# A change to a kernel

A Trainium2 kernel in raw Bass. Each change is traced through the code before it is run; then its result is given, and at the end why.

## The inputs

From the reference program:

~~~python
kernel_name = 'mk_decoder_postln_d2_seqx_r4_29bf66'
~~~

The reference program's inputs, by name, type and shape:

~~~text
x: float32 [16, 256, 256]
ctx_1024: float32 [16, 256, 256]
L0_attn_w_q: float32 [16, 16]
L0_attn_b_q: float32 [16, 16]
L0_attn_w_k: float32 [16, 16]
L0_attn_b_k: float32 [16, 16]
L0_attn_v_w: float32 [256, 256]
L0_attn_out_w: float32 [256, 256]
L0_xattn_w_proj: float32 [256, 256]
L0_xattn_b_proj: float32 [256]
L0_ffn_w_gate: float32 [768, 256]
L0_ffn_w_up: float32 [768, 256]
L0_ffn_w_down: float32 [256, 768]
L1_attn_W_qkv: float32 [256, 768]
L1_attn_b_qkv: float32 [768]
L1_xattn_Wq: float32 [256, 256]
L1_xattn_Wkv: float32 [256, 32]
L1_xattn_Wo: float32 [256, 256]
L1_ffn_w1: float32 [1024, 256]
L1_ffn_b1: float32 [1024]
L1_ffn_w2: float32 [256, 1024]
L1_ffn_b2: float32 [256]
L1_ffn_gamma: float32 [256]
L1_ffn_beta: float32 [256]
~~~

## The kernel

This version passes the check below. Parts that the changes do not touch are left out, as marked.

~~~python
import itertools
from contextlib import ExitStack
import concourse.bass as bass
from concourse import mybir
F32 = mybir.dt.float32
BF16 = mybir.dt.bfloat16
I16 = mybir.dt.int16
U16 = mybir.dt.uint16
I32 = mybir.dt.int32
ALU = mybir.AluOpType
ACT = mybir.ActivationFunctionType
AXX = mybir.AxisListType.X
P = 128
B, S, D = 16, 256, 256
H, DH = 16, 16
NT = S // P
DT = D // P
QUADS = H // 4
LN_EPS = 1e-5
def wait(eng, sem, value):
    if isinstance(value, int) and value <= 0:
        return
    eng.wait_ge(sem, value)
# ... lines 24 to 65 left out
def in_range(n):
    return not isinstance(n, int) or 0 <= n < B
# ... lines 68 to 87 left out
    return in_range(u) and not (name in ("xT", "cT") and u < TURNED_BEFORE[kind])
def plain_head(i):
    return 4 * (i // 4) + (i + 2) % 4
def bank_order(order):
    ring = Ring(8)
    for kind, n in order:
        for quarter in range(4 if n is not None else 0):
            for k in (2 * quarter, 2 * quarter + 1):
                for h in (2 * k, 2 * k + 1):
                    if in_range(n):
                        ring.add((kind, "scores", n * H + h))
                for i in (2 * k, 2 * k + 1):
                    if in_range(n + AHEAD):
                        ring.add((kind, "plain", (n + AHEAD) * H + i))
# ... lines 102 to 108 left out
class Stage:
    def __init__(self, kind, exp_done, max_taken, made, moved, normed):
        self.kind = kind
        self.exp_done, self.max_taken, self.made, self.moved, self.normed = exp_done, max_taken, made, moved, normed
    def wait_taken(self, pe, name, number):
        if name == "scores":
            pe.wait_ge(self.exp_done, number + 1)
# ... lines 116 to 119 left out
def attentions(nc, held, sems, order, x_all, consts, inputs, turned_dram, x_peaks=None):
    ring = bank_order(order)
    with ExitStack() as stack:
        banks = [stack.enter_context(nc.psum_tensor(f"{order[0][0]}_bank{i}", [P, 2 * S], F32)) for i in range(ring.size)]
        shapes = {"probs": [P, 2, H // 2, 2 * S], "heads_t": [P, 2, QUADS, S], "z": [P, 2, NT, D]}
        tiles = {name: stack.enter_context(nc.sbuf_tensor(f"{order[0][0]}_{name}", shape, F32)) for name, shape in shapes.items()}
        stages, last = {}, None
        for kind, (ctx_dram, weights) in inputs.items():
            last = attention(nc, kind, stack, held, sems, ring, stages, banks, tiles, x_all, consts, ctx_dram, weights, turned_dram, x_peaks, last)
# ... lines 129 to 155 left out
def attention(nc, kind, stack, held, sems, ring, stages, banks, tiles, x_all, consts, ctx_dram, weights, turned_dram, x_peaks, earlier):
    ident = consts["ident"]
# ... lines 158 to 162 left out
    def sb(name, shape, dt=F32):
        return stack.enter_context(nc.sbuf_tensor(f"{kind}_{name}", shape, dt))
    def sem(name):
        sems.append(held.enter_context(nc.semaphore(f"{kind}_{name}")))
        return sems[-1]
    def dram(name, shape):
        return nc.dram_tensor(f"{kind}_{name}", shape, F32, kind="Internal").ap()
    probs, heads_t, z = tiles["probs"], tiles["heads_t"], tiles["z"]
# ... lines 171 to 176 left out
    v_ones = sb("v_ones", [P, 4 if shared else 3, NT, 1 if shared else H, 32])
    neg_max = sb("neg_max", [P, 2, H, NT])
    max_blocks = sb("max_blocks", [P, 2, 32])
    max_dram = dram("max", [B, H, S])
    stats = sb("stats", [P, NT, 6])
    mean_var = sb("mean_var", [P, 2, NT, 2])
    var_eps = sb("var_eps", [P, NT])
    rstd = sb("rstd", [P, NT])
# ... lines 185 to 197 left out
    if own:
        qk_t = sb("qk_t", [P, 2, 2 * DT, S])
        by_head = nc.dram_tensor("by_head", [B, H, S, DH], F32, kind="Internal").ap()
# ... lines 201 to 203 left out
        row_sum = sb("row_sum", [P, NT, H])
        heads = sb("heads", [P, NT, D])
    else:
        heads_dram = dram("heads", [B, QUADS, P, S])
        recip_dram = dram("recip", [B, H, S])
# ... lines 209 to 219 left out
    weights_in, set_up, ones_ready, rows_set, v_set = (sem(name) for name in ("weights_in", "set_up", "ones_ready", "rows_set", "v_set"))
# ... lines 221 to 227 left out
    scores_ready, exp_done = sem("scores_ready"), sem("exp_done")
# ... lines 229 to 235 left out
    base_ready, rstd_ready, normed = sem("base_ready"), sem("rstd_ready"), sem("normed")
    def bank(name, number):
        return banks[ring.bank((kind, name, number))]
    def x_rows(u):
        return x_all[:, u * NT:u * NT + NT, :]
# ... lines 241 to 243 left out
    stage = Stage(kind, exp_done, max_taken, made, moved, normed)
    def sync(sp):
        def load_weights():
            for name, t in w_sb.items():
                sp.dma_start(t[:, :, :], weights[name].rearrange("(t p) n -> p t n", p=P)).then_inc(weights_in, 16)
            if own:
                for c in range(2 * DT):
                    sp.dma_start(b_qk[:, c:c + 1], weights["b_qk"].rearrange("(c p a) -> c p a", p=P, a=1)[c]).then_inc(weights_in, 16)
                sp.dma_start(b_v[:, :], weights["b_v"].rearrange("(a n) -> a n", a=1).broadcast_to([P, D])).then_inc(weights_in, 16)
            if cross:
                sp.dma_start(b_out[:, :], weights["b_out"].rearrange("(a n) -> a n", a=1).broadcast_to([P, D])).then_inc(weights_in, 16)
# ... lines 255 to 293 left out
        def read_rows(u):
            wait(sp, rows_saved, 16 * (u + 1 - E))
            wait(sp, exp_done, H * (u - 3))
# ... lines 297 to 319 left out
        def read_dense(u):
# ... lines 321 to 323 left out
            for t in range(DT):
                hs = slice(8 * t, 8 * t + 8)
                sp.dma_start(heads_d[:, u % 2, t, :], heads_dram[u].rearrange("q (j r) s -> (q j) r s", r=32)[hs, 0:DH, :]).then_inc(dense_in, 16)
                sp.dma_start(recip_d[:, u % 2, t, :], recip_dram[u, hs].unsqueeze(1).broadcast_to([8, DH, S])).then_inc(dense_in, 16)
# ... lines 328 to 374 left out
    def tensor(pe):
# ... lines 376 to 379 left out
        def pair(n, k):
            u = n + AHEAD
            now, ahead = in_range(n), in_range(u)
            if now:
                if k == 0:
                    pe.wait_ge(max_in, 16 * (n + 1))
                wait_free("scores", n * H + 2 * k)
                wait_free("scores", n * H + 2 * k + 1)
            if ahead:
# ... lines 389 to 392 left out
                wait_free("plain", u * H + 2 * k)
                wait_free("plain", u * H + 2 * k + 1)
            for c in range(NT):
                cols, part = slice(c * S, c * S + S), slice(c * P, c * P + P)
                if now:
                    for h in (2 * k, 2 * k + 1):
                        quad, r = h // 4, 32 * (h % 4)
                        keys = k_rows[r:r + ROWS_IN, n % 4, 0 if shared else quad, :]
                        mm = nc.tensor.matmul(bank("scores", n * H + h)[:, cols], keys[:, part],
                                              q_rows[r:r + ROWS_IN, n % 4, quad, :], start=True, stop=True)
                        if c == NT - 1:
                            mm.then_inc(scores_ready, 1)
                if ahead:
                    for i in (2 * k, 2 * k + 1):
                        h = plain_head(i)
                        quad, r = h // 4, 32 * (h % 4)
                        mm = nc.tensor.matmul(bank("plain", u * H + i)[:, cols],
                                              q_rows[r:r + DH, u % 4, quad, part],
                                              k_rows[r:r + DH, u % 4, 0 if shared else quad, :], start=True, stop=True)
# ... lines 412 to 423 left out
        def values(g, u, half):
            if half == 0:
                pe.wait_ge(v_ready, u + 1)
            pe.wait_ge(exp_done, u * H + 8 * half + 8)
            for quad in (2 * half, 2 * half + 1):
                for kt in range(NT):
                    for j in range(4):
                        h = 4 * quad + j
                        mm = nc.tensor.matmul(g[32 * j:32 * j + 32, (quad % 2) * S:(quad % 2) * S + S],
                                              v_ones[:, u % VS, kt, 0 if shared else h, :],
                                              probs[:, half, h % 8, kt * S:kt * S + S], start=(kt == 0), stop=(kt == NT - 1))
            return mm
        def piece(name, u):
# ... lines 437 to 456 left out
            if name in ("xT", "cT"):
                rows_of = x_rows(u) if name == "xT" else c_stage[:, u % 6, :, :]
# ... lines 459 to 463 left out
            if name in ("back0", "back1"):
                t = int(name[4])
                pe.wait_ge(moved["V1"], u + 1)
                for quad in range(QUADS):
                    mm = nc.tensor.transpose(g[:, quad * P:quad * P + P], tile_cols(heads_t[:, u % 2, quad, :])[:, t], ident[:, :])
# ... lines 469 to 474 left out
        if not shared:
            keep_running(nc, ident, banks[7][:, 0:P], 24)
# ... lines 477 to 484 left out
    def scalar(act):
        def exp(n, h):
            act.wait_ge(scores_ready, n * H + h + 1)
            half = h // 8
            if h % 8 == 0:
                wait(act, made[f"V{half}"], n)
                if earlier is not None and n == 0:
                    act.wait_ge(earlier.made[f"V{half}"], B)
            nc.scalar.activation(probs[:, half, h % 8, :], bank("scores", n * H + h)[:, :], ACT.Exp, scale=exp_scale).then_inc(exp_done, 1)
        def move_values(u, half):
# ... lines 495 to 498 left out
            name = f"V{half}"
# ... lines 500 to 502 left out
            nc.scalar.activation(heads_t[:, u % 2, 2 * half:2 * half + 2, :], bank(name, u)[:, :], ACT.Copy).then_inc(moved[name], 1)
# ... lines 504 to 532 left out
        def move_kv(u):
            act.wait_ge(made["kv"], u + 1)
            wait(act, exp_done, H * (u - 3))
# ... lines 536 to 545 left out
        if shared:
            act.wait_ge(ones_ready, 1)
            act.wait_ge(set_up, 1)
        for n in range(FIRST_STEP, LAST_STEP + 1):
            yield
            for h in range(H):
# ... lines 552 to 574 left out
    def gpsimd(pool):
# ... lines 576 to 580 left out
        def norm(u):
            pool.wait_ge(moments_done, NT * (u + 1))
            nc.gpsimd.tensor_tensor(var_eps[:, :], mean_var[:, u % 2, :, 1], consts["eps"][:, 0:NT], ALU.add).then_inc(rstd_ready, 1)
            pool.wait_ge(rstd_ready, 2 * u + 1)
            nc.gpsimd.tensor_tensor(rstd[:, :], var_eps[:, :], consts["minus_half"][:, 0:NT], ALU.pow).then_inc(rstd_ready, 1)
            if project and u == B - 1:
                return
            pool.wait_ge(rstd_ready, 2 * u + 2)
            for t in range(NT):
                nc.gpsimd.tensor_scalar(x_rows(u)[:, t, :], z[:, u % 2, t, :], mean_var[:, u % 2, t, 0:1], rstd[:, t:t + 1],
                                        ALU.subtract, ALU.mult).then_inc(normed, 1)
        for n in range(FIRST_STEP, LAST_STEP + 1):
            yield
            if cross and in_range(n - 3):
# ... lines 595 to 597 left out
                nc.gpsimd.tensor_tensor(x_bias[:, :, :], x_rows(n - 3), b_out[:, :].unsqueeze(1).broadcast_to([P, NT, D]), ALU.add).then_inc(base_ready, 1)
            if cross and in_range(n + 1):
                u = n + 1
                if u == 0:
                    pool.wait_ge(set_up, 1)
# ... lines 603 to 612 left out
    def vector(dve):
# ... lines 614 to 618 left out
        nc.vector.memset(v_ones[:, :, :, :, DH:DH + 1], 1.0).then_inc(set_up, 1)
        def turn_x(u):
            wait(dve, blocks_saved, 64 * (u - 1))
            if earlier is not None:
                dve.wait_ge(earlier.normed, NT * (u + 1))
            nc.vector.transpose(blocks[:, u % 2, :, :, :].rearrange("p b j t -> p t b j"), x_rows(u).rearrange("p t (b i) -> p t b i", i=32)).then_inc(turned, 1)
        def take_max(u, i):
            if i == 0:
                wait(dve, max_turned, u - 1)
            dve.wait_ge(plain_ready, u * H + i + 1)
            nc.vector.tensor_reduce(neg_max[:, u % 2, plain_head(i), :], bank("plain", u * H + i)[:, :].rearrange("p (t s) -> p t s", t=NT),
                                    AXX, ALU.max, negate=True).then_inc(max_taken, 1)
        def turn_max(u):
            dve.wait_ge(max_taken, u * H + H)
# ... lines 633 to 638 left out
        def normalise(u, t):
# ... lines 640 to 645 left out
            nc.vector.tensor_tensor(heads[:, t, :].rearrange("p (h d) -> p h d", d=DH), v[:, :, 0:DH],
                                    row_sum[:, t, :].unsqueeze(2).broadcast_to([P, H, DH]), ALU.mult).then_inc(moved[name], 1)
        def residual(u):
            wait(dve, normed, NT * (u - 1))
            if earlier is not None and u < 2:
                dve.wait_ge(earlier.normed, NT * B)
            if own:
                dve.wait_ge(gathered, 16 * (u + 1))
                nc.vector.tensor_tensor(z[:, u % 2, :, :], regrouped[:, u % 3, :, :], x_rows(u), ALU.add).then_inc(z_done, 1)
            else:
                base = x_rows(u)
                if cross:
                    dve.wait_ge(base_ready, u + 1)
                    base = x_bias[:, :, :]
                dve.wait_ge(made["out"], u + 1)
                nc.vector.tensor_tensor(z[:, u % 2, :, :], bank("out", u)[:, :].rearrange("p (t d) -> p t d", t=NT), base, ALU.add).then_inc(moved["out"], 1)
        def statistics(u):
# ... lines 663 to 669 left out
            for t in range(NT):
                dve.wait_ge(stats_done, NT * u + t + 1)
                nc.vector.bn_aggr(mean_var[:, u % 2, t, :], stats[:, t, :]).then_inc(moments_done, 1)
        def norm_last():
            u = B - 1
            dve.wait_ge(rstd_ready, 2 * u + 2)
            dve.wait_ge(normed, NT * u)
            for t in range(NT):
                nc.vector.tensor_scalar(x_rows(u)[:, t, :], z[:, u % 2, t, :], mean_var[:, u % 2, t, 0:1], rstd[:, t:t + 1],
                                        ALU.subtract, ALU.mult).then_inc(normed, 1)
        def take_v(u):
            if u == 0:
                dve.wait_ge(weights_in, 16 * LOADS)
                dve.wait_ge(set_up, 1)
            dve.wait_ge(made["v"], u + 1)
            wait(dve, made["V1"], u - 2)
            nc.vector.tensor_tensor(v_ones[:, u % VS, :, :, 0:DH], bank("v", u)[:, :].rearrange("p (t h d) -> p t h d", t=NT, d=DH),
                                    b_v[:, :].rearrange("p (h d) -> p h d", d=DH).unsqueeze(1).broadcast_to([P, NT, H, DH]),
# ... lines 688 to 690 left out
        def see_x(u):
            dve.wait_ge(normed, NT * (u + 1))
            nc.vector.tensor_reduce(x_peaks[:, u:u + 1], x_rows(u).rearrange("p t d -> p (t d)"), AXX, ALU.max, apply_absolute_value=True)
        for n in range(FIRST_STEP, LAST_STEP + 1):
# ... lines 695 to 697 left out
            for i in range(H):
# ... lines 699 to 706 left out
                if project and i == 11 and n - 3 == B - 1:
                    norm_last()
# ... lines 709 to 718 left out
                if cross and i == 13 and n - 3 == B - 1:
                    see_x(n - 3)
                if cross and i == 5 and n - 3 == B - 1:
                    see_x(n - 4)
            if in_range(n + AHEAD):
                turn_max(n + AHEAD)
    stage.sync, stage.tensor, stage.scalar, stage.gpsimd, stage.vector = sync, tensor, scalar, gpsimd, vector
# ... lines 726 to 732 stand in the diff
TILES = CHUNK // P
QMAX = 32767.0
FLOOR = 1e-12
HIDDEN = 768
BLOCK = 32
WIDE = DT * HIDDEN
def phase_attention(nc, held, sems, x_all, consts, x_dram, weights, ffn_weights, ffn_turned, last_weights, last_ready, ctx_dram, turned_dram):
    ident, ident_bf = consts["ident"], consts["ident_bf"]
    FIRST, LAST = -3, B + 2
    PAIRS = H // 2
    W = S + P
    LEAD = {"d0": 3, "d1": 3, "V0": 0, "out": -3, "V1": 0, "v": 1, "xT": 2}
    BANK = {name: i for i, name in enumerate(LEAD)}
    with ExitStack() as stack:
        def sb(name, shape, dt=F32):
            return stack.enter_context(nc.sbuf_tensor(f"phase_{name}", shape, dt))
        def sem(name):
            sems.append(held.enter_context(nc.semaphore(f"phase_{name}")))
            return sems[-1]
# ... lines 752 to 756 left out
        waves = sb("waves", [P, 2, 2, QUADS, S])
        v_ones = sb("v_ones", [P, 2, NT, H, 32])
        probs = sb("probs", [P, 2, H // 2, W])
        heads_t = sb("heads_t", [P, 2, QUADS, S])
        x_t = sb("x_t", [P, 2, DT, S])
        sums, recips = sb("sums", [P, 2, 32]), sb("recips", [P, 2, 32])
        heads_d, recip_d, heads_n = sb("heads_d", [P, 2, DT, S]), sb("recip_d", [P, 2, DT, S]), sb("heads_n", [P, 2, DT, S])
        z = sb("z", [P, 2, NT, D])
        stats = sb("stats", [P, NT, 6])
        mean_var = sb("mean_var", [P, 2, NT, 2])
        var_eps, rstd = sb("var_eps", [P, NT]), sb("rstd", [P, NT])
        w_v, w_out = sb("w_v", [P, DT, D]), sb("w_out", [P, DT, D])
# ... lines 769 to 775 stand in the diff
        w_raw = sb("w_raw", [P, 3, WIDE])
        w_int = sb("w_int", [P, WIDE], I16)
        blk, blk_r = sb("blk", [P, WIDE // BLOCK]), sb("blk_r", [P, WIDE // BLOCK])
        w_last = w_raw[:, :, :].rearrange("p i c -> p (i c)")[:, 0:2 * DT * 4 * D].rearrange("p (i c) -> p i c", i=2)
        EARLY = TURNED_BEFORE["cross"]
        c_stage = theta[:, :, :, :].rearrange("p i q s -> p (i q s)").rearrange("p (u t d) -> p u t d", t=NT, d=D)
        xc_t = phase[:, :, :, :, :].rearrange("p u i q s -> p (u i q s)").rearrange("p (u c s) -> p u c s", c=2 * DT, s=S)
        free = ("d0", "d1", "v", "xT", "V0", "V1", None)
        w_three = sb("w_three", [P, 2, DT * 4 * D], BF16)
        ones = sb("ones", [P, P])
        w_sums, w_size, w_recip = sb("w_sums", [P, 2]), sb("w_size", [P, 2]), sb("w_recip", [P, 2])
        banks = stack.enter_context(nc.psum_tensor("phase_banks", [P, 8, 2 * S], F32))
        weights_in, rates_in, x_in, set_up = sem("weights_in"), sem("rates_in"), sem("x_in"), sem("set_up")
        rates_turned, rates_ready, ahead_ready = sem("rates_turned"), sem("rates_ready"), sem("ahead_ready")
        doubled, rounded, phases_ready, waves_ready = sem("doubled"), sem("rounded"), sem("phases_ready"), sem("waves_ready")
# ... lines 791 to 797 stand in the diff
        recip_saved, dense_in, heads_ready = sem("recip_saved"), sem("dense_in"), sem("heads_ready")
        stats_done, moments_done, rstd_ready, normed = sem("stats_done"), sem("moments_done"), sem("rstd_ready"), sem("normed")
        def x_rows(u):
            return x_all[:, u * NT:u * NT + NT, :]
        block = stack.enter_context(nc.Block())
        @block.sync
        def _(sp):
            def load(u):
                wait(sp, x_in, 16 * u)
                sp.dma_start(x_rows(u), x_dram[u].rearrange("(t p) d -> p t d", p=P)).then_inc(x_in, 16)
# ... lines 808 to 816 left out
            def read_dense(u):
# ... lines 818 to 820 left out
                for t in range(DT):
                    hs = slice(8 * t, 8 * t + 8)
                    sp.dma_start(heads_d[:, u % 2, t, :], heads_dram[u].rearrange("q (j r) s -> (q j) r s", r=32)[hs, 0:DH, :]).then_inc(dense_in, 16)
                    sp.dma_start(recip_d[:, u % 2, t, :], recip_dram[u, hs].unsqueeze(1).broadcast_to([8, DH, S])).then_inc(dense_in, 16)
# ... lines 825 to 861 left out
        def _(pe):
            def scores(n, quad):
                if quad == 0:
                    pe.wait_ge(waves_ready, n + 1)
                if quad >= 2:
                    pe.wait_ge(exp_done, n * PAIRS + 2 * (quad - 2) + 2)
                else:
                    for name in tuple(LEAD)[4 * quad:4 * quad + 4]:
                        wait(pe, moved[name], min(n + LEAD[name], B))
                    if quad == 1:
                        wait(pe, w_moved, 10 if n > 14 else min(n - 1, 9))
# ... lines 873 to 887 stand in the diff
                            h = 4 * quad + j
                            at = (quad % 2) * S
                            mm = nc.tensor.matmul(g[32 * j:32 * j + 32, at + kt * P:at + S], v_ones[:, u % 2, kt, h, :],
                                                  probs[:, half, h % 8, kt * S:(S if kt == 0 else W)], start=(kt == 0), stop=(kt == NT - 1))
                return mm
            def projected(g, lhs, w):
                for t in range(NT):
# ... lines 895 to 897 left out
            def piece(name, n):
                u = n + LEAD[name]
                g = banks[:, BANK[name], :]
                if in_range(n):
                    pe.wait_ge(exp_done, n * PAIRS + 4 + BANK[name] // 2 + 1)
                else:
                    wait(pe, moved[name], u)
                if name in ("d0", "d1"):
                    pe.wait_ge(doubled, u + 1)
                    for half in range(2):
                        quad = 2 * int(name[1]) + half
                        for t in range(NT):
                            mm = nc.tensor.transpose(g[:, half * S + t * P:half * S + t * P + P],
                                                     x_twice[:, u % 2, t, quad, :, :, :].rearrange("p j c d -> p (j c d)"), ident[:, :])
                if name == "xT":
                    for dt in range(DT):
                        for t in range(NT):
                            mm = nc.tensor.transpose(g[:, dt * S + t * P:dt * S + t * P + P], x_rows(u)[:, t, dt * P:dt * P + P], ident[:, :])
# ... lines 916 to 928 left out
            def next_bank(job):
                name = free[job % len(free)]
                return banks[:, 7 if name is None else BANK[name], :]
            def turn_next(job):
# ... lines 933 to 939 left out
                pe.wait_ge(exp_done, B * PAIRS)
                u = job // 2
                if job % 2 == 0:
                    pe.wait_ge(normed, NT * (u + 1))
                else:
                    pe.wait_ge(c_in, 16 * EARLY)
                rows_of = x_rows(u) if job % 2 == 0 else c_stage[:, u, :, :]
# ... lines 947 to 951 left out
            def turn_weight(g):
                i, s = divmod(g, 3)
                pe.wait_ge(w_step, 6 * (i + 1))
                for a in range(2):
                    for b in range(2):
                        row, col = (b, 2 * s + a) if order[i] == "down" else (2 * s + b, a)
                        at = row * ffn_weights[order[i]].shape[1] + col * P
                        mm = nc.tensor.transpose(banks[:, 7, (2 * a + b) * P:(2 * a + b) * P + P], w_raw[:, i, at:at + P], ident[:, :])
                mm.then_inc(w_turned, 1)
            for n in range(FIRST, LAST + 1):
                if in_range(n):
                    for quad in range(QUADS):
                        scores(n, quad)
                for name in LEAD:
                    if in_range(n + LEAD[name]):
                        piece(name, n)
# ... lines 968 to 974 stand in the diff
                if n in (B, B + 1):
                    for job in range(EARLY * (n - B), EARLY * (n - B + 1)):
                        turn_next(job)
                if n == LAST:
                    pe.wait_ge(next_moved, 2 * EARLY)
# ... lines 980 to 986 stand in the diff
            def exp(n, k):
                act.wait_ge(scores_ready, n * PAIRS + k + 1)
                half, at = k // 4, 2 * (k % 4)
                if k % 4 == 0:
                    wait(act, made[f"V{half}"], n)
                nc.scalar.activation(probs[:, half, at:at + 2, :], banks[:, at:at + 2, 0:W], ACT.Exp, scale=(2.0 * DH) ** -0.5).then_inc(exp_done, 1)
            def take_waves(u):
                act.wait_ge(phases_ready, u + 1)
                wait(act, scores_ready, PAIRS * (u - 1))
                nc.scalar.activation(waves[:, u % 2, :, :, :], phase[:, u % 2, :, :, :].bitcast(I32), ACT.Sin,
                                     scale=2 * 3.141592653589793 / LUT, bias=minus_pi[:, :]).then_inc(waves_ready, 1)
            def move_values(u, half):
                name = f"V{half}"
                wait(act, heads_saved, 16 * (u - 1))
                act.wait_ge(made[name], u + 1)
                nc.scalar.activation(heads_t[:, u % 2, 2 * half:2 * half + 2, :], banks[:, BANK[name], :], ACT.Copy).then_inc(moved[name], 1)
# ... lines 1003 to 1007 left out
            def move_weight(g):
# ... lines 1009 to 1012 left out
                nc.scalar.activation(to, banks[:, 7, :].rearrange("p (a b) -> p a b", a=2), ACT.Copy).then_inc(w_moved, 1)
            def move_next(job):
                name = free[job % len(free)]
                act.wait_ge(next_made, job + 1)
                act.wait_ge(waves_ready, B)
                c = DT * (job % 2)
                nc.scalar.activation(xc_t[:, job // 2, c:c + DT, :], banks[:, 7 if name is None else BANK[name], :].rearrange("p (c s) -> p c s", c=DT), ACT.Copy).then_inc(next_moved, 1)
# ... lines 1020 to 1026 stand in the diff
                    nc.scalar.activation(x_t[:, n + 2, :, :].rearrange("p t s -> p (t s)"), banks[:, BANK["xT"], :], ACT.Copy).then_inc(moved["xT"], 1)
                if in_range(n):
                    for k in range(PAIRS):
                        exp(n, k)
                if in_range(n + 2):
                    take_waves(n + 2)
                if in_range(n):
                    move_values(n, 0)
                    move_values(n, 1)
                    save_heads(n)
                if 0 <= n - 1 < 9:
                    move_weight(n - 1)
                if n == B:
                    for job in range(2 * EARLY):
# ... lines 1041 to 1051 stand in the diff
            def double(u):
                pool.wait_ge(x_in, 16 * (u + 1))
# ... lines 1054 to 1059 stand in the diff
                nc.gpsimd.tensor_tensor(heads_n[:, u % 2, :, :], heads_d[:, u % 2, :, :], recip_d[:, u % 2, :, :], ALU.mult).then_inc(heads_ready, 1)
            def norm(u):
                pool.wait_ge(moments_done, NT * (u + 1))
# ... lines 1063 to 1071 stand in the diff
            for n in range(FIRST, LAST + 2):
                if in_range(n + 3):
# ... lines 1074 to 1079 stand in the diff
        def _(dve):
            nc.vector.tensor_reduce(cosine_j[:, :], ident[:, :].rearrange("p (j c d) -> p j c d", j=4, c=2)[:, :, 0, :], AXX, ALU.add).then_inc(ahead_ready, 1)
            dve.wait_ge(ahead_ready, 1)
            nc.vector.tensor_reduce(ahead[:, :], cosine_j[:, :], AXX, ALU.add).then_inc(ahead_ready, 1)
            dve.wait_ge(ahead_ready, 2)
            nc.vector.tensor_scalar(ahead[:, :], ahead[:, :], LUT / 4, ROUND + LUT / 2, ALU.mult, ALU.add).then_inc(ahead_ready, 1)
            dve.wait_ge(rates_turned, 1)
            nc.vector.tensor_copy(rates[:, :], banks[:, 7, 0:4 * QUADS]).then_inc(rates_ready, 1)
            half = slice(0, 2 * QUADS)
            dve.wait_ge(rates_ready, 1)
            nc.vector.scalar_tensor_tensor(rates[:, half], rates[:, half], -1.0, rates[:, half], ALU.mult, ALU.max).then_inc(rates_ready, 1)
            dve.wait_ge(rates_ready, 2)
            nc.vector.tensor_scalar(rates[:, half], rates[:, half], 1.0, None, ALU.add).then_inc(rates_ready, 1)
            dve.wait_ge(rates_ready, 3)
# ... lines 1094 to 1100 stand in the diff
                for which in range(2):
                    for i in range(2):
                        quad = 2 * int(name[1]) + i
                        at = which * QUADS + quad
                        last = nc.vector.tensor_scalar(theta[:, which, quad, :], banks[:, BANK[name], i * S:i * S + S],
                                                       rates[:, at:at + 1], rates[:, 2 * QUADS + at:2 * QUADS + at + 1], ALU.mult, ALU.add)
                last.then_inc(moved[name], 1)
# ... lines 1108 to 1119 left out
            def scale_blocks(i):
# ... lines 1121 to 1129 left out
                nc.vector.tensor_tensor(raw, raw, blk_r[:, :].unsqueeze(2).broadcast_to([P, WIDE // BLOCK, BLOCK]), ALU.mult).then_inc(w_step, 1)
            def round_blocks(i):
# ... lines 1132 to 1134 left out
                nc.vector.tensor_tensor(w_raw[:, i, :].rearrange("p (b i) -> p b i", i=BLOCK), w_int[:, :].rearrange("p (b i) -> p b i", i=BLOCK),
                                        blk[:, :].unsqueeze(2).broadcast_to([P, WIDE // BLOCK, BLOCK]), ALU.mult).then_inc(w_step, 1)
# ... lines 1137 to 1139 left out
            def take_mean():
                dve.wait_ge(w_totalled, 1)
                nc.vector.tensor_scalar(w_size[:, :], banks[:, 7, 0:2], 1.0 / (DT * 4 * D * P), 1e-5, ALU.mult, ALU.max).then_inc(w_moved, 1)
                dve.wait_ge(w_moved, 10)
                nc.vector.tensor_copy(last_ready["mean"][:, :].rearrange("p (a t) -> p a t", a=2), w_size[:, :].unsqueeze(2).broadcast_to([P, 2, NT])).then_inc(w_ternary, 1)
# ... lines 1145 to 1153 left out
            def residual(u):
                wait(dve, normed, NT * (u - 1))
                dve.wait_ge(made["out"], u + 1)
                nc.vector.tensor_tensor(z[:, u % 2, :, :], banks[:, BANK["out"], :].rearrange("p (t d) -> p t d", t=NT), x_rows(u), ALU.add).then_inc(moved["out"], 1)
                dve.wait_ge(moved["out"], u + 1)
                for t in range(NT):
                    nc.vector.bn_stats(stats[:, t, :], z[:, u % 2, t, :]).then_inc(stats_done, 1)
# ... lines 1161 to 1170 stand in the diff
            def take_v(u):
                dve.wait_ge(made["v"], u + 1)
                wait(dve, made["V1"], u - 1)
                nc.vector.tensor_copy(v_ones[:, u % 2, :, :, 0:DH].rearrange("p t h d -> p (t h) d"),
                                      banks[:, BANK["v"], :].rearrange("p (a d) -> p a d", d=DH)).then_inc(moved["v"], 1)
            def move_x(u):
                if u == 2:
                    dve.wait_ge(moved["xT"], 2)
                dve.wait_ge(made["xT"], u + 1)
                wait(dve, made["v"], u - 1)
                nc.vector.tensor_copy(x_t[:, u % 2, :, :].rearrange("p t s -> p (t s)"), banks[:, BANK["xT"], :]).then_inc(moved["xT"], 1)
            for n in range(FIRST, LAST + 1):
# ... lines 1183 to 1190 left out
                if n in (16, 17):
                    ternary(n - 16)
                if in_range(n + 3):
                    angles(n + 3, "d0")
                    angles(n + 3, "d1")
                if n == B - 1:
                    invert(n - 1)
# ... lines 1198 to 1210 stand in the diff
    def inc(self, instruction, by=1):
        instruction.then_inc(self.sem, by)
        self.value += by
        return self.value
RMAX = bass.bass_isa.ReduceOp.max
RADD = bass.bass_isa.ReduceOp.add
RING = 3
def fake_quant_ffn(nc, passed_sems, x_all, consts, x_peaks, turned_weights):
    ident = consts["ident"]
# ... lines 1220 to 1222 left out
    PAIRS = N // 2
    K_X, K_GATE, K_UP, K_SILU, K_OUT = range(5)
    with ExitStack() as stack:
        def sb(name, shape, dt=F32):
            return stack.enter_context(nc.sbuf_tensor(f"ffn_{name}", shape, dt))
        sems = []
        def sem(name):
            sems.append(stack.enter_context(nc.semaphore(f"ffn_{name}")))
            return sems[-1]
# ... lines 1232 to 1253 left out
        stats, mean_var = sb("stats", [P, TILES, 6]), sb("mean_var", [P, 2, TILES, 2])
        var_eps, rstd = sb("var_eps", [P, TILES]), sb("rstd", [P, 2, TILES])
        banks = stack.enter_context(nc.psum_tensor("ffn_banks", [P, 8, CHUNK], F32))
        set_up, peak_ready, row_ready, vals_step = sem("set_up"), sem("peak_ready"), sem("row_ready"), sem("vals_step")
# ... lines 1258 to 1265 left out
        stats_done, moments_done, rstd_done, normed = (sem(n) for n in ("stats_done", "moments_done", "rstd_done", "normed"))
# ... lines 1267 to 1269 left out
        def pair_of(job):
            at = 2 * (job % RING)
            return banks[:, at:at + 2, :]
# ... lines 1273 to 1279 left out
        def _(pe):
            def turn_peak(k):
                pe.wait_ge(peak_ready, k + 1)
                nc.tensor.transpose(banks[0:1, 7, 0:P], peak[:, k:k + 1], ident[:, :]).then_inc(row_ready, 1)
            def spread_scales(k):
                pe.wait_ge(vals_step, 6 * (k + 1))
                nc.tensor.matmul(banks[:, 6, 0:2], ones[0:1, :], vals[0:1, k, :], start=True, stop=True).then_inc(spread, 1)
# ... lines 1287 to 1300 left out
            def turn_x(c):
# ... lines 1302 to 1304 left out
                for dt in range(DT):
                    for t in range(TILES):
                        mm = nc.tensor.transpose(banks[:, 6 + dt, t * P:t * P + P], x_whole[:, c % 2, t, dt * P:dt * P + P], ident[:, :])
# ... lines 1308 to 1317 left out
            pe.wait_ge(set_up, 1)
# ... lines 1319 to 1365 left out
        def _(act):
# ... lines 1367 to 1370 left out
            def move_x(c):
                act.wait_ge(x_turned_done, c + 1)
                nc.scalar.activation(x_turned[:, 1, c * CHUNK:c * CHUNK + CHUNK], banks[:, 7, :], ACT.Copy).then_inc(x_moved1, 1)
# ... lines 1374 to 1442 left out
        def _(pool):
            pool.memset(ones[:, :], 1.0).then_inc(set_up, 1)
            for s in passed_sems:
                pool.sem_clear(s)
            for c in range(CHUNKS):
                wait(pool, rstd_done, 2 * c)
                pool.wait_ge(moments_done, TILES * (c + 1))
                nc.gpsimd.tensor_tensor(var_eps[:, :], mean_var[:, c % 2, :, 1], consts["eps"][:, 0:TILES], ALU.add).then_inc(rstd_done, 1)
                pool.wait_ge(rstd_done, 2 * c + 1)
                wait(pool, normed, TILES * (c - 1))
                nc.gpsimd.tensor_tensor(rstd[:, c % 2, :], var_eps[:, :], consts["minus_half"][:, 0:TILES], ALU.pow).then_inc(rstd_done, 1)
        @block.vector
        def _(dve):
            def take_peak(k, columns):
                nc.vector.tensor_reduce(peak[:, k:k + 1], columns, AXX, ALU.max, apply_absolute_value=True).then_inc(peak_ready, 1)
            def take_scale(k):
# ... lines 1459 to 1469 left out
                nc.vector.tensor_reduce(top[:, here], banks[0:1, 7, 0:P], AXX, ALU.max).then_inc(vals_step, 1)
# ... lines 1471 to 1478 left out
            def keep_scales(k):
                dve.wait_ge(spread, k + 1)
                nc.vector.tensor_copy(scales[:, k, :], banks[:, 6, 0:2]).then_inc(scales_ready, 1)
# ... lines 1482 to 1485 left out
            def move_x(c):
                dve.wait_ge(x_turned_done, c + 1)
                nc.vector.tensor_copy(x_turned[:, 0, c * CHUNK:c * CHUNK + CHUNK], banks[:, 6, :]).then_inc(x_moved0, 1)
# ... lines 1489 to 1517 left out
            def add_residual(c):
                wait(dve, normed, TILES * (c - 1))
# ... lines 1520 to 1525 left out
                for t in range(TILES):
                    dve.wait_ge(stats_done, c * TILES + t + 1)
                    nc.vector.bn_aggr(mean_var[:, c % 2, t, :], stats[:, t, :]).then_inc(moments_done, 1)
            def norm(c):
                dve.wait_ge(rstd_done, 2 * c + 2)
                for t in range(TILES):
                    nc.vector.tensor_scalar(x_all[:, c * TILES + t, :], z[:, c % 2, t, :], mean_var[:, c % 2, t, 0:1], rstd[:, c % 2, t:t + 1],
                                            ALU.subtract, ALU.mult).then_inc(normed, 1)
# ... lines 1534 to 1584 left out
def ternary_ffn(nc, held, sems, x_all, consts, weights, ready_weights, y_dram):
    ident = consts["ident"]
# ... lines 1587 to 1593 left out
    with ExitStack() as stack:
        def sb(name, shape, dt=F32):
            return stack.enter_context(nc.sbuf_tensor(f"ternary_{name}", shape, dt))
        def bank(name, shape, dt=F32):
            return stack.enter_context(nc.psum_tensor(f"ternary_{name}", shape, dt))
        def sem(name):
            sems.append(held.enter_context(nc.semaphore(f"ternary_{name}")))
            return sems[-1]
# ... lines 1602 to 1606 left out
        normed, h = sb("normed", [P, 2, NT, D]), sb("h", [P, 3, NT, D])
# ... lines 1608 to 1633 left out
        def _(sp):
            for out, name in ((gamma, "gamma"), (beta, "beta"), (b1, "b1"), (b2, "b2")):
                if name == "b1":
                    sp.dma_start(w1[:, :, :].rearrange("p k f -> p (k f)"), ready_weights["w1"]).then_inc(w1_in, 16)
                sp.dma_start(out[:, :], weights[name].unsqueeze(0).broadcast_to([P, weights[name].shape[0]])).then_inc(rows_in, 16)
# ... lines 1639 to 1645 left out
        def _(pe):
# ... lines 1647 to 1659 left out
            def hidden(u):
# ... lines 1661 to 1663 left out
                for t in range(NT):
                    if u:
                        pe.wait_ge(biased, (u - 1) * NT + t + 1)
                    for half in range(2):
                        cols = slice(half * HALF, half * HALF + HALF)
# ... lines 1669 to 1692 left out
        def _(act):
# ... lines 1694 to 1706 left out
            def norm(u):
                act.wait_ge(rstd1_done, 4 * (u + 1))
                wait(act, h_done, 2 * (u - 1))
                for t in range(NT):
                    nc.scalar.activation(normed[:, u % 2, t, :], x_tile(u, t), ACT.Identity, bias=shift[:, u % 2, t:t + 1], scale=rstd1[:, u % 2, t:t + 1]).then_inc(normed_done, 1)
# ... lines 1712 to 1738 left out
        def _(pool):
# ... lines 1740 to 1745 left out
            def rstd(moments, var, out, done, at):
                nc.gpsimd.tensor_tensor(var[:, :], moments[:, :, 1], consts["eps"][:, 0:NT], ALU.add).then_inc(done, 1)
                pool.wait_ge(done, at + 1)
                nc.gpsimd.tensor_tensor(out, var[:, :], consts["minus_half"][:, 0:NT], ALU.pow).then_inc(done, 1)
            def spread(u):
# ... lines 1751 to 1753 left out
                rstd(moments1[:, u % 3, :, :], var1, rstd1[:, u % 2, :], rstd1_done, 4 * u)
# ... lines 1755 to 1757 left out
            def add_bias(u):
# ... lines 1759 to 1761 left out
                nc.gpsimd.tensor_tensor(x_b2[:, u % 2, :, :], x_all[:, u * NT:u * NT + NT, :], b2[:, :].unsqueeze(1).broadcast_to([P, NT, D]), ALU.add).then_inc(x_b2_done, 1)
# ... lines 1763 to 1769 left out
            def spread2(u):
# ... lines 1771 to 1773 left out
                rstd(moments2[:, u % 3, :, :], var2, rstd2[:, u % 2, :], rstd2_done, 2 * u)
            def affine(u):
# ... lines 1776 to 1779 left out
                nc.gpsimd.tensor_tensor(h[:, u % 3, :, :], normed[:, u % 2, :, :], gamma[:, :].unsqueeze(1).broadcast_to([P, NT, D]), ALU.mult).then_inc(h_done, 1)
                pool.wait_ge(h_done, 2 * u + 1)
                nc.gpsimd.tensor_tensor(h[:, u % 3, :, :], h[:, u % 3, :, :], beta[:, :].unsqueeze(1).broadcast_to([P, NT, D]), ALU.add).then_inc(h_done, 1)
# ... lines 1783 to 1863 left out
def decoder_kernel(nc, x, ctx, L0_attn, L0_xattn, L0_ffn, L1_attn, L1_xattn, L1_ffn, y):
    with ExitStack() as stack:
        x_all = stack.enter_context(nc.sbuf_tensor("x_all", [P, B * NT, D], F32))
        ident = stack.enter_context(nc.sbuf_tensor("ident", [P, P], F32))
        ident_bf = stack.enter_context(nc.sbuf_tensor("ident_bf", [P, P], BF16))
        minus_half = stack.enter_context(nc.sbuf_tensor("minus_half", [P, 4], F32))
        eps = stack.enter_context(nc.sbuf_tensor("eps", [P, 4], F32))
        passed = stack.enter_context(nc.semaphore("passed"))
        consts = {"ident": ident, "ident_bf": ident_bf, "minus_half": minus_half, "eps": eps, "passed": passed}
        const_done = stack.enter_context(nc.semaphore("const_done"))
        with nc.Block() as block:
            @block.gpsimd
            def _(pool):
                nc.gpsimd.memset(ident[:, :], 0.0).then_inc(const_done, 1)
                nc.gpsimd.memset(minus_half[:, :], -0.5).then_inc(const_done, 1)
                nc.gpsimd.memset(eps[:, :], LN_EPS).then_inc(const_done, 1)
                pool.wait_ge(const_done, 3)
                nc.gpsimd.affine_select(out=ident[:, :], in_=ident[:, :], compare_op=ALU.not_equal, fill=1.0, base=0,
                                        pattern=[[-1, P]], channel_multiplier=1).then_inc(const_done, 1)
                pool.wait_ge(const_done, 4)
                nc.gpsimd.tensor_copy(ident_bf[:, :], ident[:, :]).then_inc(const_done, 1)
# ... lines 1885 to 1888 left out
        with ExitStack() as ffn:
# ... lines 1890 to 1893 left out
            phase_attention(nc, ffn, early_sems, x_all, consts, x, L0_attn, L0_ffn, turned_weights, L1_ffn, ternary_weights, ctx, turned_dram)
            attentions(nc, ffn, early_sems, steps("cross"), x_all, consts, {"cross": (ctx, L0_xattn)}, turned_dram, x_peaks)
            fake_quant_ffn(nc, early_sems, x_all, consts, x_peaks, turned_weights)
# ... lines 1897 to 1901 left out
        attentions(nc, stack, late_sems, own[:9] + shared[:1] + own[9:at] + late, x_all, consts, {"self": (None, L1_attn), "shared": (None, L1_xattn)}, turned_dram)
        ternary_ffn(nc, stack, late_sems, x_all, consts, L1_ffn, ternary_weights, y)
# ... lines 1904 to 1938 left out
~~~

## The check

Each version is built for the chip and then run in the instruction-level simulator with its race detector on. The run must end, and the outputs must be finite and agree with the reference within bounds. A version can fail by a data race, a semaphore race, a deadlock, NaN or inf, wrong values, a read of memory that it has not written, or a refusal by the build. The simulator fills memory that was never written with NaN and refuses most reads of bytes that still belong to an earlier tile.

## Change 1, to the kernel above

~~~diff
--- before.py
+++ after.py
@@ -726,7 +726,6 @@
     return stage
 LUT = 1024
 ROUND = float(3 << 22)
-MASKED = -30000.0
 TOKENS = B * S
 CHUNK = 512
 CHUNKS = TOKENS // CHUNK
@@ -769,7 +768,6 @@
         rate_rows = sb("rate_rows", [4 * QUADS, 4, 2, DH])
         rates = sb("rates", [P, 4 * QUADS])
         cosine_j, ahead = sb("cosine_j", [P, 4]), sb("ahead", [P, 1])
-        below = sb("below", [P, P], BF16)
         minus_pi = sb("minus_pi", [P, 1])
         heads_dram, recip_dram = dram("heads", [B, QUADS, P, S]), dram("recip", [B, H, S])
         order = ("up", "gate", "down")
@@ -791,7 +789,7 @@
         w_in, w_step, w_turned, w_moved = sem("w_in"), sem("w_step"), sem("w_turned"), sem("w_moved")
         last_in, w_summed, w_totalled, w_ternary, w_saved = (sem(n) for n in ("last_in", "w_summed", "w_totalled", "w_ternary", "w_saved"))
         c_in, next_made, next_moved, next_saved = sem("c_in"), sem("next_made"), sem("next_moved"), sem("next_saved")
-        scores_ready, exp_done = sem("scores_ready"), sem("exp_done")
+        scores_ready, exp_done, masked = sem("scores_ready"), sem("exp_done"), sem("masked")
         made = {name: sem("made_" + name) for name in LEAD}
         moved = {name: sem("moved_" + name) for name in LEAD}
         heads_saved, sums_in, recip_done = sem("heads_saved"), sem("sums_in"), sem("recip_done")
@@ -873,15 +871,12 @@
                 for kt in range(NT):
                     for j in range(4):
                         r = slice(32 * j, 32 * j + 32)
-                        nc.tensor.matmul(banks[:, 4 * (quad % 2) + j, kt * S:(S if kt == 0 else W)], waves[r, n % 2, 1, quad, kt * P:kt * P + P],
-                                         waves[r, n % 2, 0, quad, kt * P:S], start=(kt == 0), stop=False)
-                for j in range(4):
-                    diagonal = banks[:, 4 * (quad % 2) + j, :].rearrange("p (kt s) -> p kt s", kt=NT)[:, :, 0:P]
-                    mm = nc.tensor.matmul(diagonal, ident_bf[:, :], below[:, :].unsqueeze(1).broadcast_to([P, NT, P]), start=False, stop=True)
-                    if j % 2 == 1:
-                        mm.then_inc(scores_ready, 1)
+                        mm = nc.tensor.matmul(banks[:, 4 * (quad % 2) + j, kt * S:(S if kt == 0 else W)], waves[r, n % 2, 1, quad, kt * P:kt * P + P],
+                                              waves[r, n % 2, 0, quad, kt * P:S], start=True, stop=True)
+                        if kt == NT - 1 and j % 2 == 1:
+                            mm.then_inc(scores_ready, 1)
             def values(g, u, half):
-                pe.wait_ge(exp_done, u * PAIRS + 4 * half + 4)
+                pe.wait_ge(masked, NT * (2 * u + half + 1))
                 for quad in (2 * half, 2 * half + 1):
                     for kt in range(NT):
                         for j in range(4):
@@ -968,7 +963,7 @@
                 if n == FIRST:
                     pe.wait_ge(rates_in, 16 * 8)
                     nc.tensor.transpose(banks[:, 7, 0:4 * QUADS], rate_rows[:, :, :, :].rearrange("r j c d -> r (j c d)"), ident[0:4 * QUADS, 0:4 * QUADS]).then_inc(rates_turned, 1)
-                    pe.wait_ge(set_up, 4)
+                    pe.wait_ge(set_up, 2)
                     pe.wait_ge(rates_ready, 1)
                 if 0 <= n - 1 < 9:
                     turn_weight(n - 1)
@@ -980,7 +975,7 @@
                     keep_running(nc, ident, banks[:, 0, 0:P], 40)
                 if n == 14:
                     pe.wait_ge(w_summed, 2)
-                    pe.wait_ge(set_up, 6)
+                    pe.wait_ge(set_up, 4)
                     nc.tensor.matmul(banks[:, 7, 0:2], ones[:, :], w_sums[:, :], start=True, stop=True).then_inc(w_totalled, 1)
         @block.scalar
         def _(act):
@@ -1020,7 +1015,7 @@
             for a, name in ((1, "w_k"), (3, "b_k")):
                 for c in range(2):
                     nc.scalar.dma_start(rate_rows[QUADS * a:QUADS * a + QUADS, :, c, :], weights[name].rearrange("(q j) d -> q j d", j=4)).then_inc(rates_in, 16)
-            act.wait_ge(set_up, 5)
+            act.wait_ge(set_up, 3)
             for n in range(FIRST, LAST + 1):
                 if n + 2 in (0, 1):
                     act.wait_ge(made["xT"], n + 3)
@@ -1041,11 +1036,8 @@
                         move_next(job)
         @block.gpsimd
         def _(pool):
-            pool.memset(below[:, :], 0.0).then_inc(set_up, 1)
             pool.memset(v_ones[:, :, :, :, DH:32], 0.0).then_inc(set_up, 1)
-            pool.wait_ge(set_up, 2)
-            pool.affine_select(out=below[:, :], in_=below[:, :], compare_op=ALU.is_ge, fill=MASKED, base=0,
-                               pattern=[[1, P]], channel_multiplier=-1).then_inc(set_up, 1)
+            pool.wait_ge(set_up, 1)
             pool.memset(v_ones[:, :, :, :, DH:DH + 1], 1.0).then_inc(set_up, 1)
             pool.memset(minus_pi[:, :], -3.1415925).then_inc(set_up, 1)
             pool.memset(ones[:, :], 1.0).then_inc(set_up, 1)
@@ -1054,6 +1046,12 @@
                 wait(pool, made["d1"], u - 1)
                 nc.gpsimd.tensor_copy(x_twice[:, u % 2, :, :, :, :, :].rearrange("p t q j c d -> p (t q j) c d"),
                                       x_rows(u).rearrange("p t (h d) -> p (t h) d", d=DH).unsqueeze(2).broadcast_to([P, NT * H, 2, DH])).then_inc(doubled, 1)
+            def mask(u, half):
+                pool.wait_ge(exp_done, u * PAIRS + 4 * half + 4)
+                for kt in range(NT):
+                    diagonal = probs[:, half, :, kt * S:kt * S + P]
+                    pool.affine_select(out=diagonal, in_=diagonal, compare_op=ALU.is_ge, fill=0.0, base=0,
+                                       pattern=[[0, H // 2], [1, P]], channel_multiplier=-1).then_inc(masked, 1)
             def normalise(u):
                 pool.wait_ge(dense_in, 64 * (u + 1))
                 wait(pool, made["out"], u - 1)
@@ -1063,9 +1061,10 @@
                 nc.gpsimd.tensor_tensor(var_eps[:, :], mean_var[:, u % 2, :, 1], consts["eps"][:, 0:NT], ALU.add).then_inc(rstd_ready, 1)
                 pool.wait_ge(rstd_ready, 2 * u + 1)
                 nc.gpsimd.tensor_tensor(rstd[:, :], var_eps[:, :], consts["minus_half"][:, 0:NT], ALU.pow).then_inc(rstd_ready, 1)
-                if u == B - 1:
+                if u < B - 3 or u == B - 1:
                     return
                 pool.wait_ge(rstd_ready, 2 * u + 2)
+                pool.wait_ge(normed, NT * u)
                 for t in range(NT):
                     nc.gpsimd.tensor_scalar(x_rows(u)[:, t, :], z[:, u % 2, t, :], mean_var[:, u % 2, t, 0:1], rstd[:, t:t + 1],
                                             ALU.subtract, ALU.mult).then_inc(normed, 1)
@@ -1074,6 +1073,9 @@
                     double(n + 3)
                 if in_range(n - 4):
                     norm(n - 4)
+                if in_range(n):
+                    mask(n, 0)
+                    mask(n, 1)
                 if in_range(n - 2):
                     normalise(n - 2)
         @block.vector
@@ -1094,7 +1096,7 @@
             nc.vector.reciprocal(rates[:, half], rates[:, half]).then_inc(rates_ready, 1)
             dve.wait_ge(rates_ready, 4)
             dve.wait_ge(ahead_ready, 3)
-            dve.wait_ge(set_up, 4)
+            dve.wait_ge(set_up, 2)
             def angles(u, name):
                 dve.wait_ge(made[name], u + 1)
                 wait(dve, rounded, u)
@@ -1161,10 +1163,9 @@
                 for t in range(NT):
                     dve.wait_ge(stats_done, NT * u + t + 1)
                     nc.vector.bn_aggr(mean_var[:, u % 2, t, :], stats[:, t, :]).then_inc(moments_done, 1)
-            def norm_last():
-                u = B - 1
+            def divide(u):
                 dve.wait_ge(rstd_ready, 2 * u + 2)
-                dve.wait_ge(normed, NT * u)
+                wait(dve, normed, NT * u)
                 for t in range(NT):
                     nc.vector.tensor_scalar(x_rows(u)[:, t, :], z[:, u % 2, t, :], mean_var[:, u % 2, t, 0:1], rstd[:, t:t + 1],
                                             ALU.subtract, ALU.mult).then_inc(normed, 1)
@@ -1198,13 +1199,15 @@
                 if in_range(n - 3):
                     residual(n - 3)
                 if n - 3 == B - 1:
-                    norm_last()
+                    divide(B - 1)
                 if in_range(n + 3):
                     indices(n + 3)
                 if in_range(n + 1):
                     take_v(n + 1)
                 if in_range(n + 2) and n + 2 > 1:
                     move_x(n + 2)
+                if 0 <= n - 4 < B - 3:
+                    divide(n - 4)
 class Count:
     def __init__(self, sem):
         self.sem, self.value = sem, 0
~~~

### Trace

1. The hunks in order.
- `MASKED` and the SBUF tile `below` go.
- A semaphore `masked` is added.
- PE `scores`: the accumulating diagonal matmul goes, each scores matmul gets `start=True, stop=True`, and `scores_ready` moves. `values` waits on `masked` instead of `exp_done`.
- `set_up` thresholds: PE 4 to 2 and 6 to 4, Act 5 to 3, DVE 4 to 2. Pool loses two increments.
- Pool gets `mask(u, half)`, which works in place on `probs`.
- Pool `norm` returns early for `u < B - 3` and waits on `normed` before its own division.
- The Pool loop calls `mask(n, 0)` and `mask(n, 1)`.
- DVE `norm_last` becomes `divide(u)`, called for units 0 to 12 at the end of step u+4 and for unit 15 at step 18. It touches `z`, `mean_var`, `rstd`, `x_rows` and `normed`.

2. `set_up`. Pool now increments after the zeros of `v_ones` (1), its ones column (2), `minus_pi` (3) and `ones` (4). Act needs `minus_pi` and waits 3. PE needs `ones` for the `w_sums` matmul and waits 4. DVE and PE need `v_ones` and wait 2. The ones column follows `pool.wait_ge(set_up, 1)`. All counts match.

3. Scores matmuls. For each j, kt=0 writes columns 0:256 of bank `4*(quad%2)+j` and kt=1 writes 256:384. Could the second `start=True` destroy the first result? The Trainium skill's PSUM page says it clears bits, not data, and nothing accumulates here afterwards. Each row tile j has its own bank, so no two row tiles share one. The increments come at kt=1 with j=1 and j=3, two per quad and 8 per unit, equal to `PAIRS`. The TensorE page says matmuls complete in program order, so j=1 at kt=1 covers banks 0 and 1. Closed.

4. Values of the mask. `probs` is [P, 2, 8, 384]. The slices are 0:128 and 256:384, the two diagonal blocks. Pattern `[[0, 8], [1, P]]` with multiplier -1 keeps query s >= key p and fills 0 elsewhere, the same triangle as `below`. The unmasked exponent is bounded: a sum of 32 products of sines times 32^-0.5 is at most about 5.7, so exp is finite. The ones column of `v_ones` sums masked probabilities. Pool reads and writes SBUF only. Values are right.

5. Ordering of `probs`. `mask(u, half)` waits `exp_done` 8u+4*half+4. It increments `masked` twice, to 4u+2 and then 4u+4. `values` waits `NT * (2 * u + half + 1)`: for u=0, 2 and 4; for u=7, 30 and 32; for u=15, 62 and 64. The next `exp` into that half waits `made[V half]`, which follows the masked values. The `exp_done` protection formerly in `values` is implied through Pool. Closed.

6. Deadlock? At Pool step n, `norm(n-4)` comes before `mask(n)`. It needs `moments_done` from DVE step n-1 and `made["out"]` of unit n-4 from PE step n-1, which needs `masked` of unit n-1, issued by Pool in step n-1. DVE `take_v(n+1)` in step n needs PE past V1 of step n, hence `mask(n)`, which needs nothing later from DVE. `divide(n-4)` in DVE step n needs `rstd_ready` from Pool step n, issued before the mask. No cycle appears in the printed lines.

7. `z`, `mean_var` and `normed`. `residual(u)` waits `normed` 2(u-1), so `divide(u-2)`, the last reader of the same `z` slot, is complete. That divide waited for `rstd_ready` 2(u-2)+2, so Pool's read of the `mean_var` slot is over too. For `normed`, DVE increments to 26 after unit 12; Pool waits 26 for unit 13, then 28 for unit 14; DVE waits 30 for unit 15. The writers are serialised. Closed.

8. `rstd` is `sb("rstd", [P, NT])`, one buffer without a unit index. Formerly Pool both wrote and read it, except for the last unit. Now DVE reads it in `divide(u)` and Pool overwrites it in `norm(u+1)` by `tensor_tensor(rstd[:, :], var_eps..., ALU.pow)`. What holds that write behind DVE's read? In `norm(u+1)` the only waits before the pow are `moments_done` NT*(u+2) and its own add through `rstd_ready`. The new `normed` wait stands after the pow, and units below 13 return before it.

9. Take u=12, where little else runs. DVE step 16: `residual(13)` and its `bn_aggr` bring `moments_done` to 28. Units n+3, n+1 and n+2 are out of range, so `divide(12)` follows: it waits `rstd_ready` 26 and `normed` 24, and runs two `tensor_scalar` reading `rstd[:, 0:1]` and `rstd[:, 1:2]`. Pool step 17: `norm(13)` waits `moments_done` 28, met before `divide(12)`, then adds to `var_eps`, waits `rstd_ready` 27 and writes `rstd`. `residual(13)` itself waited only `normed` 24, which is `divide(11)`, so `moments_done` proves nothing about `divide(12)`.

10. Could another Pool wait supply the order? At step 16, `double` and `mask` are out of range. `normalise(14)` waits `dense_in` 960 and `made["out"]` 13. The reciprocals of unit 14 come from `invert(14)`, which DVE issues at n=15 by `if n == B - 1: invert(n - 1)`, a step before `divide(12)`. `made["out"]` 13 is PE's step-15 output. At step 17, `normalise(15)` comes after `norm(13)`. The bodies of the sync queue are partly left out, but the printed chain gives nothing later than DVE step 15 besides `moments_done`.

11. The same gap exists for the earlier units: `norm(u+1)` is released by `residual(u+1)`, placed before `divide(u)` in the same DVE step. There, `take_v` and `move_x` stand in between and widen the window. If the overwrite lands first, unit u is divided with unit u+1's statistic. Whether an omitted `invert` call orders those early units is not visible; u=12 does not depend on it.

12. `var_eps` is also reused by Pool without a wait on the previous pow when `norm` returns early. Each core handles its own partitions in sequence, so on a chip this is weaker than step 8.

13. Weighing. Masking, counts, PSUM flags and the slot reuse of `z` hold. The fault is the single-buffered `rstd`: Pool's pow for the next unit and DVE's read for the present one have no ordering wait. The forecast is a data race on `rstd`, reported before any comparison of values.

Verdict before the run: it fails with a data race (chance of passing: 10 in 100).

### Result

The version failed with a data race.

~~~text
RaceCondition: Single-core race (core 0)
READ(phase_rstd) without proper synchronization with prior op WRITE(phase_rstd) which is Pool instruction #51, but this READ is only synchronized with Pool instructions through #47.
Prior Instruction I-2857 :  PL TensorTensor wait:S[phase_rstd_ready]>=3 out=[dt.float32@phase_rstd_set:[[2, 128], [1, 2]]] in=[dt.float32@phase_var_eps_set:[[2, 128], [1, 2]], dt.float32@minus_half_set:[[4, 128], [1, 2]]] op=AluOpType.pow  update:S[phase_rstd_ready]++1
Current Instruction I-3290 : DVE TensorScalarPtr wait:S[phase_rstd_ready]>=2 out=[dt.float32@x_all_set:[[8192, 128], [1, 256]]] in=[dt.float32@phase_z_set:[[1024, 128], [1, 256]], dt.float32@phase_mean_var_set:[[8, 128], [1, 1]], dt.float32@phase_rstd_set:[[2, 128], [1, 1]]] op0=AluOpType.subtract reverse0=False op1=AluOpType.mult reverse1=False apply_transpose=False is_tensor_scalar_addr=False is_scalar_tensor_tensor=False is_tensor_tensor_scan=False negate_second_output=False  update:S[phase_normed]++1
~~~

## Trying a fix

Step 8 names the fault: the I-3290 DVE read, waiting `rstd_ready` 2, is `divide(0)`; the I-2857 write is `norm(1)`'s pow, Pool #51. Two slots repair it, since `residual(u)` waits out `divide(u-2)`. For step 12's `var_eps`, `norm(u)` also waits `rstd_ready` 2u.

~~~diff
--- before.py
+++ after.py
@@ -764,5 +764,5 @@
         stats = sb("stats", [P, NT, 6])
         mean_var = sb("mean_var", [P, 2, NT, 2])
-        var_eps, rstd = sb("var_eps", [P, NT]), sb("rstd", [P, NT])
+        var_eps, rstd = sb("var_eps", [P, NT]), sb("rstd", [P, 2, NT])
         w_v, w_out = sb("w_v", [P, DT, D]), sb("w_out", [P, DT, D])
         rate_rows = sb("rate_rows", [4 * QUADS, 4, 2, DH])
@@ -1059,7 +1059,8 @@
             def norm(u):
                 pool.wait_ge(moments_done, NT * (u + 1))
+                wait(pool, rstd_ready, 2 * u)
                 nc.gpsimd.tensor_tensor(var_eps[:, :], mean_var[:, u % 2, :, 1], consts["eps"][:, 0:NT], ALU.add).then_inc(rstd_ready, 1)
                 pool.wait_ge(rstd_ready, 2 * u + 1)
-                nc.gpsimd.tensor_tensor(rstd[:, :], var_eps[:, :], consts["minus_half"][:, 0:NT], ALU.pow).then_inc(rstd_ready, 1)
+                nc.gpsimd.tensor_tensor(rstd[:, u % 2, :], var_eps[:, :], consts["minus_half"][:, 0:NT], ALU.pow).then_inc(rstd_ready, 1)
                 if u < B - 3 or u == B - 1:
                     return
@@ -1067,5 +1068,5 @@
                 pool.wait_ge(normed, NT * u)
                 for t in range(NT):
-                    nc.gpsimd.tensor_scalar(x_rows(u)[:, t, :], z[:, u % 2, t, :], mean_var[:, u % 2, t, 0:1], rstd[:, t:t + 1],
+                    nc.gpsimd.tensor_scalar(x_rows(u)[:, t, :], z[:, u % 2, t, :], mean_var[:, u % 2, t, 0:1], rstd[:, u % 2, t:t + 1],
                                             ALU.subtract, ALU.mult).then_inc(normed, 1)
             for n in range(FIRST, LAST + 2):
@@ -1168,5 +1169,5 @@
                 wait(dve, normed, NT * u)
                 for t in range(NT):
-                    nc.vector.tensor_scalar(x_rows(u)[:, t, :], z[:, u % 2, t, :], mean_var[:, u % 2, t, 0:1], rstd[:, t:t + 1],
+                    nc.vector.tensor_scalar(x_rows(u)[:, t, :], z[:, u % 2, t, :], mean_var[:, u % 2, t, 0:1], rstd[:, u % 2, t:t + 1],
                                             ALU.subtract, ALU.mult).then_inc(normed, 1)
             def take_v(u):
~~~

`norm(u+1)` now writes the other slot. `norm(u+2)` reuses the first only after `moments_done` of unit u+2, whose `residual` waited `normed` 2(u+1), so after `divide(u)`. The added wait is for Pool's own earlier pow and cannot deadlock. The second slot costs 8 bytes per partition, while `below` freed 256. The remaining risk is a second fault in lines left out, hidden so far by this one. Chance of passing: 86 in 100.

The patched version passed the check.

The run confirms that the patched version passes; it was not run on a chip. The patch cures the fault: neighbouring units no longer share a `rstd` slot, at 8 bytes more per partition, and the division of units 0 to 12 stays on DVE. The wait on `rstd_ready` 2u was not tested alone, so its need is unproven. With one buffer, a Pool wait for `normed` `NT * u` before the pow would also hold the write behind the previous division; no run tested it.

## Why change 1 failed

The deciding rule, from the Trainium skill's overview, is that engines run independently and only a semaphore orders them. Before the change Pool itself wrote and read `rstd`, behind its own waits on `rstd_ready`, and DVE read only unit 15, after which no further `pow` comes. A chip could be harmed: unit 0 could be scaled with unit 1's statistic.

The trace in hindsight. The forecast was right, and for the real cause. Steps 8 and 9 decided it. Step 10 rested partly on left-out sync bodies. Step 11 left open whether an omitted `invert` call orders the early units; the message settles it for units 0 and 1, which are unordered. The pair traced in step 9, `norm(13)` against `divide(12)`, is not the one reported; no run reported it, though its counts hold (`moments_done` 28, `normed` 24, `rstd_ready` 26). The `var_eps` reuse doubted in step 12 is likewise not the reported pair; the patched version puts `wait(pool, rstd_ready, 2 * u)` before it, and no run shows whether it was a fault.

To carry over. When a consumer moves from the producer's engine to another, check every buffer it reads, not only the large ones, for an order that holds the producer's next write to the same bytes until that read is complete. A wait met by work issued before the read in the same step does not do this.
